# Pacing of the GpSimd row gathers: a wait on vector progress replaced by filler memsets between gathers

A Trainium2 kernel in raw Bass, reviewed for correctness before it was run.

## The reference

~~~python
import numpy as np
import jax
import jax.numpy as jnp
def _softmax(x, axis=-1):
    return jax.nn.softmax(x, axis=axis)
def _gelu(x):
    return jax.nn.gelu(x, approximate=True)
def _silu(x):
    return jax.nn.silu(x)
def _sigmoid(x):
    return jax.nn.sigmoid(x)
def _layernorm(x, axis=-1, eps=1e-05):
    m = jnp.mean(x, axis=axis, keepdims=True)
    v = jnp.var(x, axis=axis, keepdims=True)
    return (x - m) / jnp.sqrt(v + eps)
def _scatter_add(tgt, idx, src, axis=0):
    return tgt.at[idx].add(src)
def _segment_sum(src, seg, n):
    return jax.ops.segment_sum(src, seg, n)
kernel_name = 'mk_adj_resnorm_d2_adj_r2_d3a5c9'
def setup_inputs(seed: int=0):
    np.random.seed(seed)
    _w = jnp.asarray
    def _rec_inputs():
        import jax
        import jax.numpy as jnp
        _gk = jax.random.key(seed)
        x = -0.0002928 + 1 * jax.random.normal(jax.random.fold_in(_gk, 1), (2048, 256), jnp.float32)
        _a = jax.random.bernoulli(jax.random.fold_in(_gk, 2), 0.000976562, (2048, 2048))
        adj = _a
        return (x, adj)
    x, adj = _rec_inputs()
    def _L0_gnn_setup():
        import jax, jax.numpy as jnp
        import numpy as np
        N = 4096
        D = 256
        NEG = -1e+30
        key = jax.random.key(seed)
        ks = jax.random.split(key, 5)
        neuron_states = jax.random.normal(ks[0], (N, D), dtype=jnp.float32)
        adjacency = jax.random.bernoulli(ks[1], 0.05, (N, N))
        Wq = jax.random.normal(ks[2], (D, D), dtype=jnp.float32) / np.sqrt(D)
        Wk = jax.random.normal(ks[3], (D, D), dtype=jnp.float32) / np.sqrt(D)
        Wv = jax.random.normal(ks[4], (D, D), dtype=jnp.float32) / np.sqrt(D)
        return {'neuron_states': neuron_states, 'adjacency': adjacency, 'Wq': Wq, 'Wk': Wk, 'Wv': Wv}
    _L0_gnn_all = _L0_gnn_setup()
    _L0_gnn_in = {k: v for k, v in _L0_gnn_all.items() if k in ('Wq', 'Wk', 'Wv')}
    del _L0_gnn_all
    def _L1_gnn_setup():
        import jax, jax.numpy as jnp
        import numpy as np
        N = 4096
        D = 256
        NEG = -1e+30
        key = jax.random.key(seed)
        ks = jax.random.split(key, 5)
        neuron_states = jax.random.normal(ks[0], (N, D), dtype=jnp.float32)
        adjacency = jax.random.bernoulli(ks[1], 0.05, (N, N))
        Wq = jax.random.normal(ks[2], (D, D), dtype=jnp.float32) / np.sqrt(D)
        Wk = jax.random.normal(ks[3], (D, D), dtype=jnp.float32) / np.sqrt(D)
        Wv = jax.random.normal(ks[4], (D, D), dtype=jnp.float32) / np.sqrt(D)
        return {'neuron_states': neuron_states, 'adjacency': adjacency, 'Wq': Wq, 'Wk': Wk, 'Wv': Wv}
    _L1_gnn_all = _L1_gnn_setup()
    _L1_gnn_in = {k: v for k, v in _L1_gnn_all.items() if k in ('Wq', 'Wk', 'Wv')}
    del _L1_gnn_all
    return {'x': x, 'adj': adj, 'L0_gnn_Wq': _L0_gnn_in['Wq'], 'L0_gnn_Wk': _L0_gnn_in['Wk'], 'L0_gnn_Wv': _L0_gnn_in['Wv'], 'L1_gnn_Wq': _L1_gnn_in['Wq'], 'L1_gnn_Wk': _L1_gnn_in['Wk'], 'L1_gnn_Wv': _L1_gnn_in['Wv']}
def reference(x, adj, L0_gnn_Wq, L0_gnn_Wk, L0_gnn_Wv, L1_gnn_Wq, L1_gnn_Wk, L1_gnn_Wv):
    import jax
    import jax.numpy as jnp
    def _L0_gnn_ref(neuron_states, adjacency, Wq, Wk, Wv):
        import jax, jax.numpy as jnp
        import numpy as np
        N = 4096
        D = 256
        NEG = -1e+30
        q = neuron_states @ Wq.T
        k = neuron_states @ Wk.T
        v = neuron_states @ Wv.T
        mask = adjacency.T
        scores = jnp.where(mask, q @ k.T, NEG)
        attn = jax.nn.softmax(scores, axis=1)
        attn = jnp.where(mask, attn, 0.0)
        return attn @ v
    def _L1_gnn_ref(neuron_states, adjacency, Wq, Wk, Wv):
        import jax, jax.numpy as jnp
        import numpy as np
        N = 4096
        D = 256
        NEG = -1e+30
        q = neuron_states @ Wq.T
        k = neuron_states @ Wk.T
        v = neuron_states @ Wv.T
        mask = adjacency.T
        scores = jnp.where(mask, q @ k.T, NEG)
        attn = jax.nn.softmax(scores, axis=1)
        attn = jnp.where(mask, attn, 0.0)
        return attn @ v
    x = _layernorm(x + _L0_gnn_ref(x, adj, L0_gnn_Wq, L0_gnn_Wk, L0_gnn_Wv), axis=-1)
    x = _layernorm(x + _L1_gnn_ref(x, adj, L1_gnn_Wq, L1_gnn_Wk, L1_gnn_Wv), axis=-1)
    return x
_drawn_inputs = setup_inputs
def setup_inputs(seed=0):
    import zlib
    import numpy as np
    out = dict(_drawn_inputs(seed))
    spreads = {}
    factors = {}
    for name, (base, spread) in spreads.items():
        noise = np.random.default_rng([zlib.crc32(name.encode()), seed]).standard_normal(out[name].shape)
        drawn = base * np.exp(spread * noise) if base else spread * noise
        out[name] = jnp.asarray(drawn.astype(out[name].dtype))
    for name, factor in factors.items():
        out[name] = (out[name] * factor).astype(out[name].dtype)
    return out
~~~

## The kernel before

This version passed the check below.

Parts that the change does not touch are left out, as marked.

~~~python
import concourse.bass as bass
from concourse import mybir
from contextlib import ExitStack
F32 = mybir.dt.float32
BF16 = mybir.dt.bfloat16
FP8 = mybir.dt.float8e4
U32 = mybir.dt.uint32
I32 = mybir.dt.int32
ALU = mybir.AluOpType
ACT = mybir.ActivationFunctionType
AX = mybir.AxisListType.X
P = 128
N = 2048
D = 256
T = N // P
H = D // P
LAYERS = 2
EPS = 1e-5
BANK = 512
TRUE_AS_FP8 = 2.0 ** -9
NO_EDGE = -(2.0 ** 100)
G = 16
NW = N // G
WT = P // G
QUARTERS = 4
QT = T // QUARTERS
HALVES = 2
HT = T // HALVES
KW = 16
KO = 16
S = 2
SLOTS = S + KO
CODES = 32
CODE0 = 127 + 7
LR = KO + 1
PAIRS = T // 2
QUADS = T // 4
NORM_LEVELS = 12
AHEAD = 4
PAST = float(2 * N)
def edges_and_dense(nc, x, adj, wq, wk, wv, out):
    ctx = ExitStack()
    with ctx:
        def sb(name, shape, dt=F32):
            return ctx.enter_context(nc.sbuf_tensor(name, shape, dt))
        def sem(name):
            return ctx.enter_context(nc.semaphore(name))
        x1_dram = nc.dram_tensor("x1_rows", (N, D), F32, kind="Internal").ap()
        X0 = sb("X0", [P, T, D])
        X1 = sb("X1", [P, T, D])
        X = [X0, X1, X0]
        adj_words = sb("adj_words", [P, T, N // 4], U32)
        W = sb("W", [P, LAYERS, 3, H, D])
        M = sb("M", [P, LAYERS, H, D])
        WvT = sb("WvT", [P, LAYERS, H, D])
        ident = sb("ident", [P, P])
        ones = sb("ones", [P, P])
        before = sb("before", [P, P])
        iota_q = sb("iota_q", [P, P])
        iota_k = sb("iota_k", [P, KO])
        edge = sb("edge", [P, 1])
        iota_w = sb("iota_w", [1, QT, NW], BF16)
        one_h = sb("one_h", [1, P], BF16)
        row = sb("row", [P, 1], I32)
        row_lo = sb("row_lo", [P, 1], I32)
        row_exp = sb("row_exp", [P, 1], I32)
        row_pow = sb("row_pow", [P, 1], I32)
        group = sb("group", [P, WT])
        pack = sb("pack", [P, WT], BF16)
        top = sb("top", [P, T, KW])
        d_u, d_w, d_e = (sb(n, [P, QT, S], U32) for n in "d_u d_w d_e".split())
        d_code = sb("d_code", [P, QT, S])
        d_past = sb("d_past", [P, QT, S])
        e_past = sb("e_past", [P, HT])
        d_row = sb("d_row", [P, T, S], U32)
        d_none = sb("d_none", [P, T, S])
        third = sb("third", [P, T, KW])
        nbr = sb("nbr", [P, T, KO])
        held = sb("held", [P, HT, KO])
        n_over = sb("n_over", [P, T])
        half = sb("half", [P, T])
        start_half = sb("start_half", [P, T])
        shift = sb("shift", [P, T])
        count = sb("count", [P, HALVES])
        per_query = sb("per_query", [P, T, LR])
        own = sb("own", [P, T, P])
        own_t = sb("own_t", [P, T, P])
        L = sb("L", [P, HT, LR])
        k_of = sb("k_of", [P, HT])
        k_hot = sb("k_hot", [P, T, KO])
        picked = sb("picked", [P, HT, KO])
        code_e = sb("code_e", [P, HT])
        e_row = sb("e_row", [P, T], U32)
        no_slot = sb("no_slot", [P, T, KO])
        over = sb("over", [P, 5])
        over1 = sb("over1", [P, 1])
        over2 = sb("over2", [P, 1])
        over_i = sb("over_i", [P, 1], I32)
        Q = sb("Q", [P, T, D])
        xt = sb("xt", [P, 2, 2, H, P])
        xd = sb("xd", [P, T, S, D])
        xo = sb("xo", [P, T, D])
        weight = sb("weight", [P, 2, 2, P])
        list_room = X1[:, 6:T, :].rearrange("p t d -> p (t d)")
        def lent(first, width, dt=F32):
            home = list_room if dt == F32 else list_room.bitcast(dt)
            return home[:, first * HT:(first + width) * HT].rearrange("p (t k) -> p t k", t=HT)
        keys = lent(0, NW)
        codes = lent(NW, CODES)
        word_u, word_w, first_e, second_e = (lent(NW + CODES + i * KW, KW, U32) for i in range(4))
        first_p, rest, second_p, code1, code2 = (lent(NW + CODES + i * KW, KW) for i in range(4, 9))
        prod = sb("prod", [P, 2 * (S + 1), D])
        dist = sb("dist", [P, HT, P])
        neg_e = sb("neg_e", [P, 2, 2])
        score_k = sb("score_k", [P, 2, 2, KO])
        slots = sb("slots", [P, 2, 2, SLOTS])
        neg_top = sb("neg_top", [P, 2, 2])
        exps = sb("exps", [P, 2, 2, SLOTS])
        total = sb("total", [P, T])
        recip = sb("recip", [P, 2])
        inv = sb("inv", [P, T])
        shifted = sb("shifted", [P, 2, 2])
        prob = sb("prob", [P, 2, 2])
        first_row = sb("first_row", [P, 2, 2, D])
        both_rows = sb("both_rows", [P, 2, 2, D])
        y_sb = sb("y_sb", [P, 2, 2, H, P])
        bn_quad = sb("bn_quad", [P, 2, 4, 6])
        moment = sb("moment", [P, 2, 4, 2])
        var_quad, less_half, near, square = (sb(n, [P, 4]) for n in "var_quad less_half near square".split())
        guess = sb("guess", [P, 2, 4])
        off_mean = sb("off_mean", [P, 2, 4])
        started = sb("started", [P, 8])
        all_xT = Q[:, :, :].rearrange("p t d -> p (t d)").rearrange("p (h n) -> p h n", h=H)
        all_prob = own[:, :, :].rearrange("p t e -> p (t e)")
        all_probT = own_t
        row_room = xd[:, :, :, :].rearrange("p t k d -> p (t k d)")
        not_adj = row_room[:, 0:N // 4].bitcast(U32).rearrange("p (t n) -> p t n", t=T)
        one_row, new_row = (row_room[:, 2 * D + i * D:3 * D + i * D] for i in range(2))
        one_qT = row_room[:, 4 * D:5 * D].rearrange("p (h n) -> p h n", h=H)
        bn = row_room[:, 5 * D:5 * D + 6 * T].rearrange("p (t k) -> p t k", t=T)
        mean2, gap, m2, mean, gap2, m2e, var_eps, std, rstd = (
            row_room[:, 5 * D + (6 + i) * T:5 * D + (7 + i) * T] for i in range(9))
        no_edge_ident = sb("no_edge_ident", [P, P], BF16)
        bn_row = sb("bn_row", [P, 6])
        row_top, row_neg_top, row_has, row_total, row_inv, row_scale = (
            sb(n, [P, 1]) for n in "row_top row_neg_top row_has row_total row_inv row_scale".split())
        PS = ctx.enter_context(nc.psum_tensor("PS", [P, 8, BANK], F32))
        names = """w_first w_in x_in x_rest_in memsets consts dc packed chained directs keyed counted off_ps off_read shifts
            dist_ready own_ready own_t_ps own_t_sb l_ps listed over_ready flag_ps flag m_ps m_sb xt_ps xt_sb q_ps q_sb
            qe_ready s_done sk_in sk_ready cleared masked topped me_ready ds_ready totalled first_in both_in p_ready a_ready
            y_ready y_sb_ready o_ready res stats scaled normed normed_last x1_stored stored""".split()
        s = {n: sem(n) for n in names}
        names = """x_again no_edge_set no_edge staged xt_ps xt_sb q_ps q_sb slab scored topped neg_topped has exped
            t_ps t_act t_dve y_ps y_sb o_ps res stat moved inved scaled ln var_ready std_ready rstd_ready kept
            normed stored""".split()
        sa = {n: sem("all_" + n) for n in names}
        a_in = [sem(f"a_in{c}") for c in range(QUARTERS)]
        d_in = [sem(f"d_in{t}") for t in range(T)]
        o_in = [sem(f"o_in{t}") for t in range(T)]
        block = ctx.enter_context(nc.Block())
        def too_many(eng):
            eng.wait_ge(s["flag"], 1)
            return eng.If(eng.value_load(over_i[0:1, 0:1], min_val=0, max_val=P))
        def need(eng, name, value):
            if not isinstance(value, int) or value > 0:
                eng.wait_ge(s[name] if isinstance(name, str) else name, value)
        def tile(ap, t):
            return ap[:, bass.ds(t, 1), :].rearrange("p a d -> p (a d)")
        def halves(bank):
            return PS[:, bank, :].rearrange("p (j d) -> p j d", j=2)
        def words(t):
            return PS[:, t // QT, t % QT * NW:(t % QT + 1) * NW]
        def among(k):
            return 0 <= k < PAIRS
        def expanded(n, j):
            return PS[:, n % 2, j * D:j * D + D]
        def edge_tops(n):
            return PS[:, n % 2, 0:2]
        def list_bank(h):
            return 4 - h
        def own_t_bank(c):
            return c if c < 2 else 3
        def turned_for(layer, p):
            if layer == 0:
                return QUADS + p if p < QUADS else PAIRS + p - 6 if 6 <= p < 10 else None
            return PAIRS + QUADS + p if p < QUADS else None
        def last_pair(k):
            return k == PAIRS - 1
        @block.sync
        def _(sp):
            half_rows = N // 2
            def adjacency(c):
                at_q = c * QT * P // 4
                sp.dma_start(adj_words[:, :, at_q:at_q + QT * P // 4],
                             adj[:, at_q:at_q + QT * P // 4].rearrange("(t p) n -> p t n", p=P)).then_inc(a_in[c], 16)
            adjacency(0)
            adjacency(1)
            for i, w in enumerate((wq[0], wk[0])):
                sp.dma_start(W[:, 0, i, :, :], w.rearrange("(h p) d -> p h d", p=P)).then_inc(s["w_first"], 16)
            sp.dma_start(X0[:, 0:T // 2, :], x[0:half_rows, :].rearrange("(t p) d -> p t d", p=P)).then_inc(s["x_in"], 16)
            adjacency(2)
            adjacency(3)
            sp.dma_start(X0[:, T // 2:T, :], x[half_rows:N, :].rearrange("(t p) d -> p t d", p=P)).then_inc(s["x_rest_in"], 16)
            for n, i, w in ((0, 2, wv[0]), (1, 0, wq[1]), (1, 1, wk[1]), (1, 2, wv[1])):
                sp.dma_start(W[:, n, i, :, :], w.rearrange("(h p) d -> p h d", p=P)).then_inc(s["w_in"], 16)
            for layer, rows, name in ((0, x1_dram, "x1_stored"), (1, out, "stored")):
                for k in range(PAIRS):
                    if last_pair(k):
                        sp.wait_ge(s["normed_last"], 2 * (layer + 1))
                    else:
                        sp.wait_ge(s["normed"], (T - 2) * layer + 2 * (k + 1))
                    sp.dma_start(rows[2 * P * k:2 * P * (k + 1), :].rearrange("(t p) d -> p t d", p=P),
                                 X[layer + 1][:, 2 * k:2 * k + 2, :]).then_inc(s[name], 16)
            sp.wait_ge(s["stored"], 16 * PAIRS)
            with too_many(sp):
                sp.dma_start(X0[:, :, :], x.rearrange("(t p) d -> p t d", p=P)).then_inc(sa["x_again"], 16)
                sp.wait_ge(sa["normed"], LAYERS * T)
                sp.dma_start(out.rearrange("(t p) d -> p t d", p=P), X[LAYERS][:, :, :]).then_inc(sa["stored"], 16)
                sp.wait_ge(sa["stored"], 16)
        @block.gpsimd
        def _(pool):
            pool.memset(group[:, :], 1.0).then_inc(s["memsets"], 1)
            pool.iota(row[:, :], pattern=[[0, 1]], base=0, channel_multiplier=1).then_inc(s["consts"], 1)
            pool.memset(ident[:, :], 0.0).then_inc(s["memsets"], 1)
            pool.memset(before[:, :], 1.0).then_inc(s["memsets"], 1)
            pool.wait_ge(s["memsets"], 3)
            pool.affine_select(out=group[:, :], in_=group[:, :], compare_op=ALU.is_ge, fill=0.0, base=0,
                               pattern=[[-G, WT]], channel_multiplier=1).then_inc(s["memsets"], 1)
            pool.wait_ge(s["memsets"], 4)
            pool.affine_select(out=group[:, :], in_=group[:, :], compare_op=ALU.is_ge, fill=0.0, base=G - 1,
                               pattern=[[G, WT]], channel_multiplier=-1).then_inc(s["consts"], 1)
            pool.iota(iota_w[:, :, :], pattern=[[0, QT], [1, NW]], base=0, channel_multiplier=0,
                      allow_small_or_imprecise_dtypes=True).then_inc(s["consts"], 1)
            pool.memset(one_h[:, :], 1.0).then_inc(s["consts"], 1)
            pool.affine_select(out=ident[:, :], in_=ident[:, :], compare_op=ALU.not_equal, fill=1.0, base=0,
                               pattern=[[-1, P]], channel_multiplier=1).then_inc(s["consts"], 1)
            pool.affine_select(out=before[:, :], in_=before[:, :], compare_op=ALU.is_ge, fill=0.0, base=-1,
                               pattern=[[1, P]], channel_multiplier=-1).then_inc(s["consts"], 1)
            pool.memset(ones[:, :], 1.0).then_inc(s["consts"], 1)
            pool.iota(iota_q[:, :], pattern=[[1, P]], base=0, channel_multiplier=0,
                      allow_small_or_imprecise_dtypes=True).then_inc(s["consts"], 1)
            pool.iota(iota_k[:, :], pattern=[[1, KO]], base=0, channel_multiplier=0,
                      allow_small_or_imprecise_dtypes=True).then_inc(s["consts"], 1)
            pool.iota(edge[:, :], pattern=[[0, 1]], base=0, channel_multiplier=1,
                      allow_small_or_imprecise_dtypes=True).then_inc(s["consts"], 1)
            pool.memset(xd[:, HT:T, :, :], 0.0).then_inc(s["cleared"], 1)
            pool.memset(xo[:, 0:HT, :], 0.0).then_inc(s["cleared"], 1)
            pool.wait_ge(s["cleared"], 4)
            def direct(rows, t):
                for k in range(S):
                    pool.indirect_dma_start(xd[:, t, k, :], None, rows,
                                            bass.IndirectOffsetOnAxis(ap=d_row[:, t, k:k + 1], axis=0),
                                            bounds_check=N - 1, oob_is_err=False).then_inc(d_in[t], 16)
            def overflow(rows, t):
                pool.indirect_dma_start(xo[:, t, :], None, rows,
                                        bass.IndirectOffsetOnAxis(ap=e_row[:, t:t + 1], axis=0),
                                        bounds_check=N - 1, oob_is_err=False).then_inc(o_in[t], 16)
            for c in (0, 1):
                pool.wait_ge(s["directs"], c + 1)
                for t in range(QT * c, QT * c + QT):
                    direct(x, t)
            pool.wait_ge(s["listed"], 1)
            for t in range(HT):
                overflow(x, t)
            for c in (2, 3):
                pool.wait_ge(s["directs"], c + 1)
                for t in range(QT * c, QT * c + QT):
                    direct(x, t)
            pool.wait_ge(s["listed"], 2)
            for t in range(HT, T):
                overflow(x, t)
            pool.wait_ge(s["x1_stored"], 16 * PAIRS)
            for t in range(T):
                if t >= AHEAD:
                    pool.wait_ge(s["s_done"], (S + 1) * (T + t - AHEAD + 1))
                direct(x1_dram, t)
                overflow(x1_dram, t)
            with too_many(pool):
                pool.memset(no_edge_ident[:, :], 0.0).then_inc(sa["no_edge_set"], 1)
                pool.wait_ge(sa["no_edge_set"], 1)
                pool.affine_select(out=no_edge_ident[:, :], in_=no_edge_ident[:, :], compare_op=ALU.not_equal,
                                   fill=NO_EDGE / TRUE_AS_FP8, base=0, pattern=[[-1, P]],
                                   channel_multiplier=1).then_inc(sa["no_edge"], 1)
                for layer in range(LAYERS):
                    if layer == 0:
                        pool.wait_ge(sa["x_again"], 16)
                    else:
                        pool.wait_ge(sa["normed"], layer * T)
                    with pool.Fori(0, T) as t:
                        pool.wait_ge(sa["xt_ps"], t + (layer * T + 1))
                        pool.tensor_copy(one_row[:, :], tile(X[layer], t)).then_inc(sa["staged"], 1)
                    with pool.Fori(0, T) as t:
                        pool.wait_ge(sa["res"], t + (layer * T + 2))
                        pool.tensor_copy(tile(X[layer + 1], t), new_row[:, :]).then_inc(sa["kept"], 1)
        @block.scalar
        def _(act):
            def weights(n, bank, into, nth):
                act.wait_ge(s["m_ps"], nth)
                act.activation(into[:, n, :, :], PS[:, bank, :].rearrange("p (h d) -> p h d", h=H), ACT.Copy).then_inc(s["m_sb"], 1)
            def rows_turned(z):
                act.wait_ge(s["xt_ps"], z + 1)
                act.activation(xt[:, z % 2, :, :, :], PS[:, 6, :].rearrange("p (j h n) -> p j h n", j=2, h=H),
                               ACT.Copy).then_inc(s["xt_sb"], 1)
            def queries(z):
                k = z % PAIRS
                act.wait_ge(s["q_ps"], z + 1)
                if z >= PAIRS:
                    act.wait_ge(s["s_done"], 2 * (S + 1) * (k + 1))
                act.activation(Q[:, 2 * k:2 * k + 2, :], halves(7), ACT.Copy).then_inc(s["q_sb"], 1)
            def distances(h):
                act.wait_ge(s["shifts"], h + 1)
                need(act, "own_ready", HT * h)
                for t in range(HT * h, HT * h + HT):
                    act.activation(dist[:, t % HT, :], iota_q[:, :], ACT.Abs, bias=shift[:, t:t + 1]).then_inc(s["dist_ready"], 1)
            def own_turned(c):
                act.wait_ge(s["own_t_ps"], c + 1)
                act.activation(own_t[:, QT * c:QT * c + QT, :], PS[:, own_t_bank(c), :].rearrange("p (t q) -> p t q", t=QT),
                               ACT.Copy).then_inc(s["own_t_sb"], 1)
            weights(0, 4, M, 1)
            rows_turned(0)
            for z in range(1, 4):
                rows_turned(z)
                queries(z - 1)
            queries(3)
            distances(0)
            own_turned(0)
            own_turned(1)
            weights(0, 5, WvT, 2)
            def exponents(layer, p):
                n = layer * PAIRS + p
                act.wait_ge(s["topped"], n + 1)
                need(act, "both_in", 2 * (n - 1))
                for j in range(2):
                    t = 2 * p + j
                    act.activation(exps[:, n % 2, j, :], slots[:, n % 2, j, :], ACT.Exp, bias=neg_top[:, n % 2, j:j + 1],
                                   scale=-1.0, accum_out=total[:, t:t + 1]).then_inc(s["totalled"], 1)
            def first_rows(layer, p):
                n = layer * PAIRS + p
                act.wait_ge(s["totalled"], 2 * (n + 1))
                for j in range(2):
                    act.activation(first_row[:, n % 2, j, :], xd[:, 2 * p + j, 0, :], ACT.Copy,
                                   scale=exps[:, n % 2, j, 0:1]).then_inc(s["first_in"], 1)
            def overflow_weights(layer, p):
                n = layer * PAIRS + p
                act.wait_ge(s["ds_ready"], n + 1)
                act.activation(prob[:, n % 2, :], shifted[:, n % 2, :], ACT.Exp, scale=-1.0).then_inc(s["p_ready"], 1)
                act.wait_ge(s["p_ready"], n + 1)
                need(act, "y_ready", 2 * (n - 1))
                for j in range(2):
                    act.activation(weight[:, n % 2, j, :], own_t[:, 2 * p + j, :], ACT.Copy,
                                   scale=prob[:, n % 2, j:j + 1]).then_inc(s["a_ready"], 1)
            def summed(layer, p):
                n = layer * PAIRS + p
                act.wait_ge(s["y_ready"], 2 * (n + 1))
                need(act, "o_ready", n - 1)
                act.activation(y_sb[:, n % 2, :, :, :], PS[:, 4, :].rearrange("p (j h n) -> p j h n", j=2, h=H),
                               ACT.Copy).then_inc(s["y_sb_ready"], 1)
            def normal(layer, k):
                m = layer * QUADS + k // 2
                act.wait_ge(s["scaled"], m + 1)
                for j in range(2):
                    i = k % 2 * 2 + j
                    xn = X[layer + 1][:, 2 * k + j, :]
                    act.activation(xn, xn, ACT.Identity, bias=off_mean[:, m % 2, i:i + 1],
                                   scale=guess[:, m % 2, i:i + 1]).then_inc(s["normed"], 1)
            for layer in range(LAYERS):
                for p in range(PAIRS + 2):
                    z = turned_for(layer, p)
                    if z is not None:
                        rows_turned(z)
                    if among(p):
                        exponents(layer, p)
                        first_rows(layer, p)
                    if layer == 0 and p == 1:
                        distances(1)
                    if z is not None:
                        queries(z)
                    if among(p):
                        overflow_weights(layer, p)
                    if layer == 0 and p in (2, 3):
                        own_turned(p)
                    if layer == 0 and p == 4:
                        weights(1, 7, M, 3)
                    if layer == 0 and p == 5:
                        weights(1, 6, WvT, 4)
                    if among(p - 4) and p < PAIRS:
                        normal(layer, p - 4)
                    if among(p):
                        summed(layer, p)
                    if p == PAIRS:
                        normal(layer, PAIRS - 4)
                        normal(layer, PAIRS - 3)
                        normal(layer, PAIRS - 2)
            with too_many(act):
                for layer in range(LAYERS):
                    with act.Fori(0, T) as t:
                        act.wait_ge(sa["xt_ps"], t + (layer * T + 2))
                        act.activation(all_xT[:, :, bass.ds(t * P, P)],
                                       PS[:, 6, 0:D].rearrange("p (h n) -> p h n", h=H), ACT.Copy).then_inc(sa["xt_sb"], 1)
                    with act.Fori(0, T) as t:
                        act.wait_ge(sa["q_ps"], t + (layer * T + 1))
                        act.activation(one_qT[:, :, :], PS[:, 6, 0:D].rearrange("p (h n) -> p h n", h=H),
                                       ACT.Copy).then_inc(sa["q_sb"], 1)
                        act.wait_ge(sa["neg_topped"], t + (layer * T + 1))
                        act.activation(all_prob, PS[:, 0:4, :].rearrange("p b n -> p (b n)"), ACT.Exp,
                                       bias=row_neg_top[:, :], accum_out=row_total[:, :]).then_inc(sa["exped"], 1)
                        for c in (1, 3):
                            act.wait_ge(sa["t_ps"], t * 4 + (layer * T * 4 + c + 1))
                            act.activation(all_probT[:, 4 * c:4 * c + 4, :],
                                           PS[:, 5, :].rearrange("p (k n) -> p k n", k=4), ACT.Copy).then_inc(sa["t_act"], 1)
                        act.wait_ge(sa["y_ps"], t + (layer * T + 1))
                        act.activation(y_sb[:, 0, 0, :, :], PS[:, 7, 0:D].rearrange("p (h n) -> p h n", h=H),
                                       ACT.Copy).then_inc(sa["y_sb"], 1)
                    act.wait_ge(sa["var_ready"], layer + 1)
                    act.activation(std[:, :], var_eps[:, :], ACT.Sqrt).then_inc(sa["std_ready"], 1)
        @block.vector
        def _(dve):
            chains = {"c": 0}
            def chain(op):
                op.then_inc(s["chained"], 1)
                chains["c"] += 1
                return chains["c"]
            def chained(nth=None):
                dve.wait_ge(s["chained"], nth or chains["c"])
            def moments(s, layer):
                dve.tensor_tensor(mean2[:, :], bn[:, :, 1], bn[:, :, 4], ALU.add).then_inc(s["ln"], 1)
                dve.tensor_tensor(gap[:, :], bn[:, :, 1], bn[:, :, 4], ALU.subtract).then_inc(s["ln"], 1)
                dve.tensor_tensor(m2[:, :], bn[:, :, 2], bn[:, :, 5], ALU.add).then_inc(s["ln"], 1)
                dve.wait_ge(s["ln"], 6 * layer + 3)
                dve.tensor_scalar(mean[:, :], mean2[:, :], 0.5, None, ALU.mult).then_inc(s["ln"], 1)
                dve.scalar_tensor_tensor(out=gap2[:, :], in0=gap[:, :], scalar=0.25, in1=gap[:, :],
                                         op0=ALU.mult, op1=ALU.mult).then_inc(s["ln"], 1)
                dve.tensor_scalar(m2e[:, :], m2[:, :], 1.0 / D, EPS, ALU.mult, ALU.add).then_inc(s["ln"], 1)
                dve.wait_ge(s["ln"], 6 * layer + 6)
                dve.tensor_tensor(var_eps[:, :], m2e[:, :], gap2[:, :], ALU.add).then_inc(s["var_ready"], 1)
                dve.wait_ge(s["std_ready"], layer + 1)
                dve.reciprocal(rstd[:, :], std[:, :]).then_inc(s["rstd_ready"], 1)
                dve.wait_ge(s["rstd_ready"], layer + 1)
            dve.memset(started[:, 0:1], 0.0).then_inc(s["res"], 1)
            dve.memset(xd[:, 0:HT, :, :], 0.0).then_inc(s["cleared"], 1)
            dve.memset(xo[:, HT:T, :], 0.0).then_inc(s["cleared"], 1)
            dve.wait_ge(s["consts"], 2)
            chain(dve.tensor_scalar(row_lo[:, :], row[:, :], G - 1, None, ALU.bitwise_and))
            chained()
            chain(dve.tensor_scalar(row_exp[:, :], row_lo[:, :], 127 + 9 + 7, None, ALU.add))
            chained()
            chain(dve.tensor_scalar(row_pow[:, :], row_exp[:, :], 23, None, ALU.logical_shift_left))
            chained()
            dve.tensor_scalar(pack[:, :], group[:, :], row_pow[:, :].bitcast(F32), None, ALU.mult).then_inc(s["dc"], 1)
            def direct_rows(c):
                tiles = slice(QT * c, QT * c + QT)
                dve.wait_ge(s["packed"], c + 1)
                for t in range(QT * c, QT * c + QT):
                    chain(dve.max(top[:, t, 0:8], words(t)))
                chained()
                chain(dve.tensor_copy(d_u[:, :, :], top[:, tiles, 0:S]))
                chained()
                chain(dve.tensor_scalar(d_w[:, :, :], d_u[:, :, :], NW - 1, None, ALU.bitwise_and))
                chain(dve.tensor_scalar(d_past[:, :, :], top[:, tiles, 0:S], float(NW), PAST, ALU.is_lt, ALU.mult))
                chain(dve.tensor_scalar(d_e[:, :, :], top[:, tiles, 0:S].bitcast(U32), 23, None, ALU.logical_shift_right))
                chained()
                chain(dve.scalar_tensor_tensor(out=d_code[:, :, :], in0=d_w[:, :, :], scalar=float(G), in1=d_e[:, :, :],
                                               op0=ALU.mult, op1=ALU.add))
                chained()
                dve.scalar_tensor_tensor(out=d_row[:, tiles, :], in0=d_code[:, :, :], scalar=-float(CODE0), in1=d_past[:, :, :],
                                         op0=ALU.add, op1=ALU.max).then_inc(s["directs"], 1)
                chain(dve.tensor_scalar(d_none[:, tiles, :], top[:, tiles, 0:S], float(NW), -NO_EDGE, ALU.is_lt, ALU.mult))
            def more_words(h):
                chained()
                for t in range(HT * h, HT * h + HT):
                    n = chain(dve.match_replace(out=keys[:, t % HT, :], in_to_replace=top[:, t, 0:8], in_values=words(t),
                                                imm_value=0.0))
                dve.wait_ge(s["chained"], n)
                dve.memset(started[:, 1:2], 0.0).then_inc(s["keyed"], 1)
                for t in range(HT * h, HT * h + HT):
# ... lines 476 to 569 left out
            def products(layer, p, i):
# ... lines 571 to 573 left out
                if i == 0:
                    dve.wait_ge(s["q_sb"], n + 1)
                    need(dve, "s_done", 6 * n)
                if k < S:
                    if k == 0:
                        dve.wait_ge(d_in[t], 16 * S * (layer + 1))
                    dve.tensor_tensor_reduce(
                        out=prod[:, i, :], in0=Q[:, t, :], in1=xd[:, t, k, :], op0=ALU.mult, op1=ALU.add, scale=-1.0,
                        scalar=d_none[:, t, k:k + 1], accum_out=slots[:, n % 2, j, k:k + 1]).then_inc(s["s_done"], 1)
                else:
                    if j == 0:
                        dve.wait_ge(s["qe_ready"], n + 1)
                    dve.wait_ge(o_in[t], 16 * (layer + 1))
                    dve.tensor_tensor_reduce(
                        out=prod[:, i, :], in0=expanded(n, j), in1=xo[:, t, :], op0=ALU.mult, op1=ALU.add, scale=-1.0,
                        scalar=0.0, accum_out=neg_e[:, n % 2, j:j + 1]).then_inc(s["s_done"], 1)
            def edge_scores(layer, p):
                n = layer * PAIRS + p
                dve.wait_ge(s["s_done"], 6 * (n + 1))
                dve.tensor_tensor(score_k[:, n % 2, :, :], k_hot[:, 2 * p:2 * p + 2, :],
                                  neg_e[:, n % 2, :, None].to_broadcast([P, 2, KO]), ALU.mult).then_inc(s["sk_in"], 1)
# ... lines 595 to 760 left out
        def _(pe):
# ... lines 762 to 940 left out
            with too_many(pe):
                pe.wait_ge(sa["no_edge"], 1)
                for layer in range(LAYERS):
# ... lines 944 to 950 left out
                    with pe.Fori(0, T) as t:
# ... lines 952 to 962 left out
                        for h in range(H):
                            for c in range(4):
                                last = nc.tensor.matmul(PS[:, c, :], one_qT[:, h, :], all_xT[:, h, c * BANK:c * BANK + BANK],
                                                        start=False, stop=(h == H - 1), skip_group_check=True)
                        last.then_inc(sa["scored"], 1)
# ... lines 968 to 990 left out
def kernel(**inputs):
# ... lines 992 to 996 left out
    for name, value in inputs.items():
# ... lines 998 to 1001 left out
        ap[name] = nc.dram_tensor(f"in_{name}", a.shape, mybir.dt.from_np(a.dtype), kind="ExternalInput").ap()
    out = nc.dram_tensor("out", (N, D), F32, kind="ExternalOutput").ap()
# ... lines 1004 to 1007 left out
~~~

## The change

The second layer's gathers from `x1_dram` used to be held to at most `AHEAD` tiles in front of the vector engine through a wait on `s_done`. This version drops that wait, so GpSimd may run through all sixteen tiles as soon as `x1_rows` is stored. It spaces the gathers out instead with a short GpSimd memset of a scratch tile `pause` after each `indirect_dma_start`, in both layers. The gathered data, its completion semaphores and all the arithmetic stay the same.

~~~diff
--- before.py
+++ after.py
@@ -35,9 +35,8 @@
 LR = KO + 1
 PAIRS = T // 2
 QUADS = T // 4
 NORM_LEVELS = 12
-AHEAD = 4
 PAST = float(2 * N)
 def edges_and_dense(nc, x, adj, wq, wk, wv, out):
     ctx = ExitStack()
     with ctx:
@@ -154,8 +153,9 @@
             t_ps t_act t_dve y_ps y_sb o_ps res stat moved inved scaled ln var_ready std_ready rstd_ready kept
             normed stored""".split()
         sa = {n: sem("all_" + n) for n in names}
         a_in = [sem(f"a_in{c}") for c in range(QUARTERS)]
+        pause = sb("pause", [P, BANK], BF16)
         d_in = [sem(f"d_in{t}") for t in range(T)]
         o_in = [sem(f"o_in{t}") for t in range(T)]
         block = ctx.enter_context(nc.Block())
         def too_many(eng):
@@ -250,12 +250,14 @@
                 for k in range(S):
                     pool.indirect_dma_start(xd[:, t, k, :], None, rows,
                                             bass.IndirectOffsetOnAxis(ap=d_row[:, t, k:k + 1], axis=0),
                                             bounds_check=N - 1, oob_is_err=False).then_inc(d_in[t], 16)
+                    pool.memset(pause[:, :], 0.0)
             def overflow(rows, t):
                 pool.indirect_dma_start(xo[:, t, :], None, rows,
                                         bass.IndirectOffsetOnAxis(ap=e_row[:, t:t + 1], axis=0),
                                         bounds_check=N - 1, oob_is_err=False).then_inc(o_in[t], 16)
+                pool.memset(pause[:, :], 0.0)
             for c in (0, 1):
                 pool.wait_ge(s["directs"], c + 1)
                 for t in range(QT * c, QT * c + QT):
                     direct(x, t)
@@ -270,10 +272,8 @@
             for t in range(HT, T):
                 overflow(x, t)
             pool.wait_ge(s["x1_stored"], 16 * PAIRS)
             for t in range(T):
-                if t >= AHEAD:
-                    pool.wait_ge(s["s_done"], (S + 1) * (T + t - AHEAD + 1))
                 direct(x1_dram, t)
                 overflow(x1_dram, t)
             with too_many(pool):
                 pool.memset(no_edge_ident[:, :], 0.0).then_inc(sa["no_edge_set"], 1)
~~~

## The check

The check is the build for the chip, then a run in the instruction-level simulator with its race detector on. The run must end, and the outputs must be finite and agree with the reference within bounds. The ways it can end:

A. it passes
B. a data race: two accesses to the same memory (SBUF, PSUM or DRAM) that nothing orders, a PSUM bank conflict among them
C. a semaphore race: a wait that different increments can meet, or an increment or clear that is not ordered with a wait and can change what the wait sees
D. deadlock or hang: instructions wait on each other for ever, whether the build finds the cycle, the simulator stops, or the run times out
E. NaN or inf turns up in an output or on the way
F. wrong values: finite, but they differ from the reference by more than the check allows
G. a read of memory that was never written or still holds another tile's data, or an access out of bounds
H. the build refuses the kernel: no space, an operand or instruction that the hardware rules do not allow, or a check of the builder such as low-precision accumulation
I. the chip stops the program with an error

## The review, before the run

**The removed wait.** `pool.wait_ge(s["s_done"], (S + 1) * (T + t - AHEAD + 1))` was first met at t = 4 with value 3·17 = 51. Layer 0 accounts for 48, so the wait paced against layer 1 consumption. It could also have hidden a write-after-read on `xd` and `xo`, so that needs checking.
- All gathers follow `pool.wait_ge(s["x1_stored"], 16 * PAIRS)`, which is 128 and needs all eight stores.
- The stores wait for `normed` up to 14 and `normed_last` up to 2.
- Each normalised tile follows its residual, its PE sum, its `first_rows` read of `xd` and its edge products. Layer 0 readers are therefore finished.
- Tiles 0 to 3 already relied on this path alone in the version that passed. Safe.

**Gather semaphores.** Each `d_in[t]` gets 2·16 per layer, and readers wait for `16 * S * (layer + 1)`, which is 32 then 64. Each `o_in[t]` gets 16 per layer, with waits at 16 and 32. Layer 1 increments start only after layer 0 is stored, so no wait can be met by the wrong layer. Nothing increments less than before. Safe.

**Deadlock.** One wait is gone and none was added. Forty-eight gathers of 128 rows make about 6144 descriptors per side. Read as 16 partitions of 16 KiB for each ring, the scratch the Trainium skill describes holds about 16384 descriptors of 16 bytes. Unlikely to stall.

**Fallback branch.** Pool writes `one_row`, which aliases `xd`, only after `sa["x_again"]`. SP issues that after `stored` reaches 128. Safe.

**Space.** `pause` is 512 bf16, or 1 KiB per partition. With each tensor rounded to 32 bytes, the earlier allocations come to about 211072 bytes. The total becomes 212096 against about 212,800 (about 208 KiB). It fits with under 1 KiB to spare, so a coarser alignment would make the build refuse it.

**Values.** `pause` is never read. Rows skipped by the bounds check keep their zeros or earlier finite rows and remain masked. Numerics are unchanged.

**The new scratch writes.** `pool.memset(pause[:, :], 0.0)` follows each gather: twice per `direct`, once per `overflow`, so 48 per layer and 96 in all. Every one writes the same 128×512 elements. None carries a `then_inc`, so no wait can name its completion.

Inside `direct` the sequence is gather, memset, gather, memset, with no wait. The second memset may therefore be issued while the first is still writing. The gather between them does not help, since its increment on `d_in[t]` reports the DMA's data and Pool does not wait on it. Later Pool waits on `directs`, `listed` and `x1_stored` concern other engines.

The Trainium skill's GPSIMD reference says that consecutive Pool instructions form no barrier and that completion gates only what waits on the semaphore. On silicon the same core would write the same zeros in order, so the value is harmless. A detector that works from semaphore order does not see that.

The surrounding code treats same-engine rewrites as needing order. `prod` is a scratch output of `tensor_tensor_reduce`; in the code shown nothing reads it, yet it has six slots, and `need(dve, "s_done", 6 * n)` holds their reuse until the earlier writes finish. `started` uses separate columns for its dummy memsets in the lines shown. Pool also waits on `memsets` before editing `group` in place. `pause` has neither rotation nor a wait.

**Least trust:** the back-to-back unsignalled memsets of `pause` in `direct`, first reached at t = 0, k = 0 and 1. The remaining doubt is whether the detector excuses write-after-write on one in-order engine.

Chances: A 0.33, B 0.57, C 0.02, D 0.02, E 0.005, F 0.01, G 0.005, H 0.035, I 0.005.

Forecast: B

## The result

The version failed with a data race.

~~~text
RaceCondition: Single-core race (core 0)
WRITE(pause) without proper synchronization with prior op WRITE(pause) which is Pool instruction #23, but this WRITE is only synchronized with Pool instructions through #21.
Prior Instruction I-141 :  PL Memset out=[dt.bfloat16@pause_set:[[512, 128], [1, 512]]] mode=Const constant=0 
Current Instruction I-145 :  PL Memset out=[dt.bfloat16@pause_set:[[512, 128], [1, 512]]] mode=Const constant=0 
~~~

## The repair

A later version passed the same check. Against the failing version:

~~~diff
--- before.py
+++ after.py
@@ -140,19 +140,19 @@
         mean2, gap, m2, mean, gap2, m2e, var_eps, std, rstd = (
             row_room[:, 5 * D + (6 + i) * T:5 * D + (7 + i) * T] for i in range(9))
         no_edge_ident = sb("no_edge_ident", [P, P], BF16)
         bn_row = sb("bn_row", [P, 6])
         row_top, row_neg_top, row_has, row_total, row_inv, row_scale = (
             sb(n, [P, 1]) for n in "row_top row_neg_top row_has row_total row_inv row_scale".split())
         PS = ctx.enter_context(nc.psum_tensor("PS", [P, 8, BANK], F32))
         names = """w_first w_in x_in x_rest_in memsets consts dc packed chained directs keyed counted off_ps off_read shifts
             dist_ready own_ready own_t_ps own_t_sb l_ps listed over_ready flag_ps flag m_ps m_sb xt_ps xt_sb q_ps q_sb
-            qe_ready s_done sk_in sk_ready cleared masked topped me_ready ds_ready totalled first_in both_in p_ready a_ready
+            rested qe_ready s_done sk_in sk_ready cleared masked topped me_ready ds_ready totalled first_in both_in p_ready a_ready
             y_ready y_sb_ready o_ready res stats scaled normed normed_last x1_stored stored""".split()
         s = {n: sem(n) for n in names}
         names = """x_again no_edge_set no_edge staged xt_ps xt_sb q_ps q_sb slab scored topped neg_topped has exped
             t_ps t_act t_dve y_ps y_sb o_ps res stat moved inved scaled ln var_ready std_ready rstd_ready kept
             normed stored""".split()
         sa = {n: sem("all_" + n) for n in names}
         a_in = [sem(f"a_in{c}") for c in range(QUARTERS)]
         pause = sb("pause", [P, BANK], BF16)
         d_in = [sem(f"d_in{t}") for t in range(T)]
@@ -237,32 +237,37 @@
             pool.affine_select(out=before[:, :], in_=before[:, :], compare_op=ALU.is_ge, fill=0.0, base=-1,
                                pattern=[[1, P]], channel_multiplier=-1).then_inc(s["consts"], 1)
             pool.memset(ones[:, :], 1.0).then_inc(s["consts"], 1)
             pool.iota(iota_q[:, :], pattern=[[1, P]], base=0, channel_multiplier=0,
                       allow_small_or_imprecise_dtypes=True).then_inc(s["consts"], 1)
             pool.iota(iota_k[:, :], pattern=[[1, KO]], base=0, channel_multiplier=0,
                       allow_small_or_imprecise_dtypes=True).then_inc(s["consts"], 1)
             pool.iota(edge[:, :], pattern=[[0, 1]], base=0, channel_multiplier=1,
                       allow_small_or_imprecise_dtypes=True).then_inc(s["consts"], 1)
+            rests = {"n": 0}
+            def rest():
+                need(pool, "rested", rests["n"])
+                pool.memset(pause[:, :], 0.0).then_inc(s["rested"], 1)
+                rests["n"] += 1
             pool.memset(xd[:, HT:T, :, :], 0.0).then_inc(s["cleared"], 1)
             pool.memset(xo[:, 0:HT, :], 0.0).then_inc(s["cleared"], 1)
             pool.wait_ge(s["cleared"], 4)
             def direct(rows, t):
                 for k in range(S):
                     pool.indirect_dma_start(xd[:, t, k, :], None, rows,
                                             bass.IndirectOffsetOnAxis(ap=d_row[:, t, k:k + 1], axis=0),
                                             bounds_check=N - 1, oob_is_err=False).then_inc(d_in[t], 16)
-                    pool.memset(pause[:, :], 0.0)
+                    rest()
             def overflow(rows, t):
                 pool.indirect_dma_start(xo[:, t, :], None, rows,
                                         bass.IndirectOffsetOnAxis(ap=e_row[:, t:t + 1], axis=0),
                                         bounds_check=N - 1, oob_is_err=False).then_inc(o_in[t], 16)
-                pool.memset(pause[:, :], 0.0)
+                rest()
             for c in (0, 1):
                 pool.wait_ge(s["directs"], c + 1)
                 for t in range(QT * c, QT * c + QT):
                     direct(x, t)
             pool.wait_ge(s["listed"], 1)
             for t in range(HT):
                 overflow(x, t)
             for c in (2, 3):
                 pool.wait_ge(s["directs"], c + 1)
~~~

## Which parts matter

Each of these was run through the same check:

- only the part of the repair at lines 149 to 149 (from `qe_ready s_done sk_in sk_ready cleared masked topped me_ready ds_ready`) of the failing version: failed with a data race, as before
- only the part of the repair at lines 246 to 246 (from `pool.memset(xd[:, HT:T, :, :], 0.0).then_inc(s["cleared"], 1)`) of the failing version: failed with a data race, as before
- the repair without its part at lines 254 to 254 (from `pool.memset(pause[:, :], 0.0)`) of the failing version: failed with a data race, as before
- the repair without its part at lines 259 to 259 (from `pool.memset(pause[:, :], 0.0)`) of the failing version: failed with a data race, as before

## Why

**The fault.** The change adds `pause = sb("pause", [P, BANK], BF16)` and, after every gather, `pool.memset(pause[:, :], 0.0)`. The call appears in `direct`, where it runs once for each of the two `k`, and in `overflow`. Over sixteen tiles that is 48 writes per layer and 96 in all, every one to the same 128 × 512 elements.

None of these memsets carries a `then_inc`, so none of them signals its own completion. Nothing between two of them can supply the missing order:
- The gather's `.then_inc(d_in[t], 16)` reports the arrival of the gathered rows, and Pool does not wait on it there.
- Pool's later waits on `directs`, `listed` and `x1_stored` name no increment made by these memsets.

**The message.** Both instructions it names are Pool memsets with the access pattern `[[512, 128], [1, 512]]` on `pause`. The prior write is Pool instruction #23, and the current one "is only synchronized with Pool instructions through #21". The checker does not take issue order on Pool as proof that an earlier write has finished; it wants a wait that covers #23. In code order the first such pair is the two memsets of the first `direct` call. The message does not say which trip it caught, and its numbering is not explained.

**The repair.** `rest()` does two things. `need(pool, "rested", rests["n"])` waits until all memsets of `pause` issued so far have completed, and `.then_inc(s["rested"], 1)` signals the new one. `need` skips the first call, where the value is 0. After that the call with `rests["n"]` equal to n waits for n, and exactly n increments precede it from one engine. The last call waits for 95, so the wait can always be met. This really orders the writes; it does not hide them from the checker.

**What the runs of parts show.**
- Adding only the changed line of semaphore names, which brings in `rested`, leaves the race. So does adding only the definition of `rest()`. In both cases the raw memsets remain.
- Leaving the raw memset in `direct` fails with a data race, and so does leaving it in `overflow`. Both call sites must change.
- The name and the definition are needed because `rest()` is called and looks up `s["rested"]`. That follows from the code; removing either from the full repair was not run.

**What has nothing to do with it.** The deleted wait on `s_done` with `AHEAD` is not restored, and the repaired version passes. Its removal is therefore not the fault, and the path through `x1_stored` is enough for the second layer's gathers under this check. The size of `pause` is not at fault either, since the repair keeps it.

**Not settled.** What exactly ordered Pool through #21 is not shown. Whether the memsets pace the gathers as intended, and what the added waits cost, is not shown by any run. Removing the memsets, or giving each its own bytes, was not run.

## On a chip

Probably only the checker objects: every memset writes the same zeros to the same bytes and no line shown reads `pause`. The Trainium skill's GPSIMD Engine Reference says each Q7 core serves its own sixteen partitions of every instruction and starts the next after finishing its share, so each byte's writes come from one core in turn. No run on a chip is shown.

## The review in hindsight

The forecast was B, and the review named the unsignalled memsets of `pause`, two of which the message reports. The deciding step was "None carries a `then_inc`, so no wait can name its completion", joined to the observation that the increment on `d_in[t]` belongs to the DMA and that Pool does not wait on it.

The review left 0.33 on a pass because the detector might excuse write-after-write on one in-order engine. The code held some evidence against that, which the review used: the held reuse of `prod`, and Pool's wait for `memsets` to reach 4 between two `affine_select` instructions on `group`. The second of those also reads `group`, so that wait does not settle the question for writes alone.

Clearing the removed `AHEAD` wait was also right, as the repaired version passes without it. So was the finding that `pause` fits, since the repair keeps it. The naming of t = 0, k = 0 and 1 agrees with code order, but the message does not confirm the trip.

## What to carry to other kernels

When filler or dummy instructions are added, treat their scratch output as a real buffer: the race detector reported two writes to it on one engine even though no line shown reads it. Look for a wait that covers each such write, or an explicit drain, before the next write to the same bytes, at every call site; here leaving either site unsignalled still failed. A DMA's semaphore placed between two compute instructions orders neither of them unless it is waited on, and even then it does not report earlier compute that the issuing engine had not waited for or drained.
